# A change to a kernel

A Trainium2 kernel in raw Bass. Each change is traced through the code before it is run; then its result is given, and at the end why.

## The inputs

From the reference program:

~~~python
kernel_name = 'mk_seq_preln_d4_jaxref_r8_61da82'
~~~

The reference program's inputs, by name, type and shape:

~~~text
L0_attn_x: float32 [4, 512, 128]
L0_attn_Wq: float32 [128, 128]
L0_attn_Wk: float32 [128, 128]
L0_attn_Wv: float32 [256, 128]
L0_attn_Wg: float32 [256, 128]
L0_attn_Wgk1: float32 [32, 128]
L0_attn_Wgk2: float32 [128, 32]
L0_attn_bgk2: float32 [128]
L0_attn_Wout: float32 [128, 256]
L0_attn_rms_w: float32 [64]
L0_ffn_w_gate: float32 [16, 128]
L0_ffn_w1_e: float32 [16, 64, 128]
L0_ffn_w3_e: float32 [16, 64, 128]
L0_ffn_w2_e: float32 [16, 128, 64]
L0_ffn_w1_s: float32 [128, 128]
L0_ffn_w3_s: float32 [128, 128]
L0_ffn_w2_s: float32 [128, 128]
L1_attn_q_a: float32 [16, 128, 64]
L1_attn_q_b: float32 [16, 64, 8]
L1_attn_k_a: float32 [16, 128, 64]
L1_attn_k_b: float32 [16, 64, 8]
L1_attn_v_w: float32 [128, 128]
L1_attn_v_b: float32 [128]
L1_attn_o_w: float32 [128, 128]
L1_attn_o_b: float32 [128]
L1_ffn_up: float32 [8, 256, 128]
L1_ffn_gate: float32 [8, 256, 128]
L1_ffn_down: float32 [8, 128, 256]
L1_ffn_router: float32 [8, 128]
L1_ffn_w_up_s: float32 [256, 128]
L1_ffn_w_gate_s: float32 [256, 128]
L1_ffn_w_down_s: float32 [128, 256]
L2_attn_ln1_g: float32 [128]
L2_attn_ln1_b: float32 [128]
L2_attn_ln2_g: float32 [128]
L2_attn_ln2_b: float32 [128]
L2_attn_ca_sub_w: float32 [2, 384, 128]
L2_attn_ca_Wl_w: float32 [1, 2]
L2_attn_ca_W_w: float32 [384, 128]
L2_attn_ca_B_w: float32 [384, 128]
L2_attn_ca_sub_b: float32 [2, 384]
L2_attn_ca_Wl_b: float32 [1, 2]
L2_attn_ca_W_b: float32 [384]
L2_attn_ca_B_b: float32 [384]
L2_attn_cp_sub_w: float32 [2, 128, 128]
L2_attn_cp_Wl_w: float32 [1, 2]
L2_attn_cp_W_w: float32 [128, 128]
L2_attn_cp_B_w: float32 [128, 128]
L2_attn_cp_sub_b: float32 [2, 128]
L2_attn_cp_Wl_b: float32 [1, 2]
L2_attn_cp_W_b: float32 [128]
L2_attn_cp_B_b: float32 [128]
L2_attn_cf_sub_w: float32 [2, 512, 128]
L2_attn_cf_Wl_w: float32 [1, 2]
L2_attn_cf_W_w: float32 [512, 128]
L2_attn_cf_B_w: float32 [512, 128]
L2_attn_cf_sub_b: float32 [2, 512]
L2_attn_cf_Wl_b: float32 [1, 2]
L2_attn_cf_W_b: float32 [512]
L2_attn_cf_B_b: float32 [512]
L2_attn_cm_sub_w: float32 [2, 128, 512]
L2_attn_cm_Wl_w: float32 [1, 2]
L2_attn_cm_W_w: float32 [128, 512]
L2_attn_cm_B_w: float32 [128, 512]
L2_attn_cm_sub_b: float32 [2, 128]
L2_attn_cm_Wl_b: float32 [1, 2]
L2_attn_cm_W_b: float32 [128]
L2_attn_cm_B_b: float32 [128]
L2_ffn_w1_w: float32 [512, 128]
L2_ffn_w1_s: float32 [512]
L2_ffn_w2_w: float32 [512, 128]
L2_ffn_w2_s: float32 [512]
L2_ffn_h1_w: float32 [512, 512]
L2_ffn_h1_s: float32 [512]
L2_ffn_h2_w: float32 [512, 512]
L2_ffn_h2_s: float32 [512]
L2_ffn_w3_w: float32 [128, 512]
L2_ffn_w3_s: float32 [128]
L3_attn_Wq: float32 [1024, 128]
L3_attn_bq: float32 [1024]
L3_attn_Wk: float32 [1024, 128]
L3_attn_bk: float32 [1024]
L3_attn_Wv: float32 [1024, 128]
L3_attn_bv: float32 [1024]
L3_attn_Wo: float32 [128, 1024]
L3_attn_bo: float32 [128]
L3_ffn_wg: float32 [128, 8]
L3_ffn_w1: float32 [8, 128, 512]
L3_ffn_b1: float32 [8, 512]
L3_ffn_w2: float32 [8, 512, 128]
L3_ffn_b2: float32 [8, 128]
~~~

## The kernel

This version passes the check below. Parts that the changes do not touch are left out, as marked.

~~~python
from contextlib import ExitStack
import concourse.bass as bass
from concourse import mybir
import numpy as np
STAGES = (0, 1, 2, 3, 4, 5, 6, 7)
ALU = mybir.AluOpType
ACT = mybir.ActivationFunctionType
AX = mybir.AxisListType
F32 = mybir.dt.float32
F32R = mybir.dt.float32r
BF16 = mybir.dt.bfloat16
U32 = mybir.dt.uint32
P = 128
B, S, D = 4, 512, 128
TPC = S // P
# ... lines 16 to 31 left out
        self.eng, self.sem, self.base, self.total, self.n = eng, sem, base, total, 0
# ... lines 33 to 36 left out
    def wait(self, n=None):
# ... lines 38 to 43 left out
class Shared:
    def __init__(self, nc, ctx, weights, extra):
# ... lines 46 to 49 left out
        self.identb = ctx.enter_context(nc.sbuf_tensor("identb", [P, P], BF16))
        self.mhalf = ctx.enter_context(nc.sbuf_tensor("mhalf", [P, NT], F32))
        self.sems, self.old_sems, self.fresh, self.stale = ExitStack(), ExitStack(), [], []
        order = list(weights.values())
        width = [max([w.shape[1] for w, _ in order[i::2]] or [1]) for i in range(2)]
        self.wbuf = [ctx.enter_context(nc.sbuf_tensor(f"wbuf{i}", [P, width[i]], F32)) for i in range(2)]
        self.wsem = {s: ctx.enter_context(nc.semaphore(f"weights_loaded_{s}")) for s in weights}
        if 3 in weights:
            self.fields_cleared = ctx.enter_context(nc.semaphore("fields_cleared"))
            self.sorted_put = ctx.enter_context(nc.semaphore("sorted_rows_put"))
            self.sorted_stored = ctx.enter_context(nc.semaphore("sorted_y_stored"))
            self.by_expert = nc.dram_tensor("rows_by_expert", [SORT_ROWS, D + 1], F32, kind="Internal").ap()
            self.by_token = nc.dram_tensor("rows_by_token", [T + SORT_TILES * P, D], F32, kind="Internal").ap()
        if 7 in weights:
# ... lines 64 to 69 stand in the diff
        return s
    def stage_over(self):
        self.old_sems.close()
        self.old_sems, self.sems = self.sems, ExitStack()
# ... lines 74 to 76 left out
        out, at = {}, 0
        for name, rows, n in self.weights[stage][1]:
# ... lines 79 to 81 left out
    def spare(self, ctx, name, stage, n):
        order = list(self.weights)
        at = order.index(stage) + 1
# ... lines 85 to 88 left out
        return ctx.enter_context(self.nc.sbuf_tensor(name, [P, n], F32))[:, :]
    def gen(self, w):
        out, at = {}, 0
# ... lines 92 to 95 left out
    def load_weights(self, eng, stage):
        buf = self.wbuf[list(self.weights).index(stage) % 2]
        src = self.weights[stage][0]
        eng.dma_start(buf[:, 0:src.shape[1]], src).then_inc(self.wsem[stage], 16)
# ... lines 100 to 103 left out
        at = order.index(stage) + 1
        if at < len(order):
            self.load_weights(eng, order[at])
class LayerNorm:
    def __init__(self, sh, ctx, tag, ps=None, src=None, keep=None, affine=None, split=False, twice=False):
# ... lines 109 to 113 left out
        self.sh, self.ps, self.keep, self.affine = sh, ps, keep, affine
        self.src = sh.x if src is None else src
        sb = lambda n, shape: ctx.enter_context(nc.sbuf_tensor(f"{tag}_{n}", shape, F32))
        sem = lambda n: sh.sem(f"{tag}_{n}")
        self.stats = sb("ln_stats", [P, NT, 6])
# ... lines 119 to 122 left out
        self.s_eps, self.s_rstd = sem("ln_eps_added"), sem("ln_rstd_done")
        self.s_xn, self.s_T, self.ready = sem("ln_scaled"), sem("ln_transposed"), sem("xnT_ready")
    def xn_tile(self, c, i):
        return self.xn[:, c * TPC + i, :] if self.keep is not None else self.xn[:, c % 2, i, :]
    def vector(self, dve):
        nc = self.sh.nc
        for t in range(NT):
            nc.vector.bn_stats(self.stats[:, t, :], self.src[:, t, :]).then_inc(self.s_stats, 1)
            if t >= 1:
                dve.wait_ge(self.s_stats, t)
                nc.vector.bn_aggr(self.mv[:, t - 1, :], self.stats[:, t - 1, :]).then_inc(self.s_mv, 1)
        dve.wait_ge(self.s_stats, NT)
        nc.vector.bn_aggr(self.mv[:, NT - 1, :], self.stats[:, NT - 1, :]).then_inc(self.s_mv, 1)
        for t in range(NT):
            c, i = divmod(t, TPC)
            if i == 0:
                dve.wait_ge(self.s_rstd, c + 1)
# ... lines 140 to 143 left out
    def stats_of(self, dve, c):
        nc = self.sh.nc
        for t in range(c * TPC, (c + 1) * TPC):
            nc.vector.bn_stats(self.stats[:, t, :], self.src[:, t, :]).then_inc(self.s_stats, 1)
        for t in range(c * TPC, (c + 1) * TPC):
            dve.wait_ge(self.s_stats, t + 1)
            nc.vector.bn_aggr(self.mv[:, t, :], self.stats[:, t, :]).then_inc(self.s_mv, 1)
    def scaled(self, dve, c):
        self.scaled_by(self.sh.nc.vector, dve, c)
    def scaled_by(self, maker, eng, c):
        eng.wait_ge(self.s_rstd, c + 1)
# ... lines 155 to 162 left out
    def low_part_by(self, maker, eng, c):
        cs = slice(c * S, (c + 1) * S)
        eng.wait_ge(self.ready, c + 1)
# ... lines 166 to 171 left out
    def rstd_of(self, pool, c):
# ... lines 173 to 182 left out
        nc.gpsimd.tensor_tensor(self.rstd[:, ts], self.rstd[:, ts], self.sh.mhalf[:, ts],
                                ALU.pow).then_inc(self.s_rstd, 1)
    def turned(self, pe, c, ps=None):
        if ps is None:
            ps = self.ps[c % 2]
            if c >= 2:
                pe.wait_ge(self.ready, c - 1)
# ... lines 190 to 194 left out
    def copied(self, act, c, ps=None):
# ... lines 196 to 207 left out
        last.then_inc(self.ready, 1)
# ... lines 209 to 226 left out
    def scalar(self, which=None):
# ... lines 228 to 234 left out
def ranks(nc, st, rank, s, before, gt, eq, parts=(0, 1, 2)):
# ... lines 236 to 258 left out
def gated_linear_attention(sh, stage, heads=4, dk=32, dv=64, rank=32, gate_norm=32.0, rms_eps=1e-5):
# ... lines 260 to 265 left out
    with ExitStack() as ctx:
        sb = lambda m, shape, dt=F32: ctx.enter_context(nc.sbuf_tensor(f"{tag}_{m}", shape, dt))
        sem = lambda m: sh.sem(f"{tag}_{m}")
        bank = lambda m, n=1: ctx.enter_context(nc.psum_tensor(f"{tag}_{m}", [P, n, S], F32))
        odd = [bank(f"odd_jobs{i}")[:, 0, :] for i in range(2)]
        ps_a, ps_o = bank("pair_products", heads), bank("o", 2)
        ln = LayerNorm(sh, ctx, tag, [ps_o[:, 0, :], ps_o[:, 1, :]])
# ... lines 273 to 290 left out
        zq = sb("scaled_q_by_head", [P, len(low), heads, S // 2])
# ... lines 292 to 306 left out
        s_y, s_x = sem("y_ready"), sem("x_updated")
# ... lines 308 to 314 left out
        by_head = lambda a: a.rearrange("p i (h e) -> p (i h) e", h=heads)
        HALF = heads * W // 2
        def low_place(m, i, k):
            if m == low[0]:
                return ps_a[k:k + W, i, place[m]:place[m] + HALF]
            return ps_a[k:k + W, bank_of[m], i * HALF:(i + 1) * HALF]
# ... lines 321 to 327 stand in the diff
                jobs.append(("b", 1))
            if c + 2 < B:
                jobs += project_jobs(c + 2)
            if c:
                jobs.append(("y", c - 1))
            if c + 1 < B:
                jobs += [("vg", c + 1, i) for i in range(TPC)]
            if c + 2 < B:
                jobs.append(("b", c + 2))
            jobs += [("S", c, i) for i in range(TPC - 1)]
        jobs += [("y", B - 1, 0), ("y", B - 1, 1)]
        part = lambda k: slice(k * TPC * heads // 2, (k + 1) * TPC * heads // 2)
        two = lambda k: slice(k * TPC // 2, (k + 1) * TPC // 2)
        def odd_bank(*job):
            return odd[jobs.index(job) % 2]
        def emptied(job):
            what, c = job[0], job[1]
            if what == "vg":
                return [(s_v, c * TPC + job[2] + 1)]
            if what == "S":
                return [(s_upd, (c * (TPC - 1) + job[2] + 1) * heads)]
            if what in "qk":
                return [(s_qk, 2 * c + "qk".index(what) + 1)]
            return [({"gk": s_gk, "z": s_z, "b": s_bs, "kd": s_kd, "y": s_x}[what], c + 1 + sum(job[2:]))]
        block = ctx.enter_context(nc.Block())
        @block.sync
        def _(sp):
            sh.load_next(sp, stage)
            for c in range(B):
# ... lines 357 to 359 left out
                for h in range(heads):
# ... lines 361 to 363 left out
        def _(pool):
# ... lines 365 to 381 left out
            pool.wait_ge(sh.wsem[stage], 16)
            def exponents(c):
# ... lines 384 to 394 left out
                nc.gpsimd.tensor_tensor(by_chunk(fac[:, LAST, :]),
                                        by_chunk(bc)[:, :, P - 1:P].broadcast_to([P, TPC, P]),
                                        by_chunk(bc), SUB).then_inc(s_expo, 1)
            def weigh_gate(c):
                pool.wait_ge(s_gate, (c + 1) * TPC)
                mine = by_head(gate[:, c % 2, :, :])
                nc.gpsimd.tensor_tensor(mine, mine, w["rms_w"].unsqueeze(1).broadcast_to([P, TPC * heads, dv]),
                                        MUL).then_inc(s_gw, 1)
            def rms(c):
# ... lines 404 to 406 left out
                nc.gpsimd.tensor_tensor(rrms[:, :], ss[:, :], sh.mhalf[:, 0:TPC * heads], ALU.pow).then_inc(s_rms, 1)
# ... lines 408 to 420 left out
                    exponents(c + 2)
                if c + 1 < B:
                    rms(c)
            for k in range(2):
# ... lines 425 to 431 stand in the diff
                    for s, n in emptied(jobs[k - 2]):
                        pe.wait_ge(s, n)
                return odd[k % 2]
            def project(c):
                pe.wait_ge(ln.ready, c + 1)
# ... lines 437 to 456 left out
            def values(c):
                for i in range(TPC):
                    ps = take("vg", c, i)
                    at = c * S + i * P
                    nc.tensor.matmul(ps, sh.xnT[:, at:at + P], w["wvg"], start=True, stop=True).then_inc(s_vg, 1)
            windows_of = [(i, k) for i in range(TPC) for k in range(0, P, W)]
            def same(c):
                pe.wait_ge(s_qk, (c + 1) * 2)
                pe.wait_ge(s_qx[c % 2], (c // 2 + 1) * heads * 16)
# ... lines 466 to 505 left out
            def states(c):
# ... lines 507 to 516 left out
                def carried(i):
                    pe.wait_ge(s_upd, (c * (TPC - 1) + i) * heads)
# ... lines 519 to 552 left out
            def turn_half(k):
                pe.wait_ge(s_og, B + k)
                for i in range(TPC)[two(k)]:
                    for n in range(2):
                        last = nc.tensor.transpose(ps_a[:, n, i * P:(i + 1) * P], og[:, i, n * P:(n + 1) * P], sh.ident[:, :])
                last.then_inc(s_ogT, 1)
            def project_half(k):
                ps = take("y", B - 1, k)
                pe.wait_ge(s_ogTs, 2 * (B + k))
                for i in range(TPC)[two(k)]:
                    for n in range(2):
                        last = nc.tensor.matmul(ps[:, i * P:(i + 1) * P], ogT[:, n, i * P:(i + 1) * P],
                                                w["wout"][:, n * D:(n + 1) * D], start=(i % 2 == 0 and n == 0),
# ... lines 566 to 577 stand in the diff
            pe.wait_ge(ln.ready, B)
            for c in range(B):
                far(c)
                to_end(c)
# ... lines 582 to 590 left out
                if c + 1 < B:
                    values(c + 1)
# ... lines 593 to 600 left out
        def _(act):
            act.wait_ge(sh.wsem[stage], 16)
            nc.scalar.copy(b[:, 0, 0:1], sh.mhalf[:, 0:1])
            def project(c):
# ... lines 605 to 608 left out
                if c >= 2:
                    act.wait_ge(s_qall, c - 1)
                    act.wait_ge(s_round, ROUNDS * (c - 2) + 1)
                    act.wait_ge(s_qx[c % 2], (c // 2) * heads * 16)
# ... lines 613 to 627 left out
            def factors_all(c):
                act.wait_ge(s_bs, c + 1)
                if c >= 2:
                    act.wait_ge(s_upd, (c - 1) * (TPC - 1) * heads)
# ... lines 632 to 637 left out
            def gates(c):
                if c >= 2:
                    act.wait_ge(s_og, c - 1)
                for i in range(TPC):
                    act.wait_ge(s_vg, c * TPC + i + 1)
                    nc.scalar.activation(gate[:, c % 2, i, :], odd_bank("vg", c, i)[:, E:2 * E],
                                         ACT.Silu).then_inc(s_gate, 1)
# ... lines 645 to 677 left out
            def turned_half(k):
# ... lines 679 to 681 left out
                at = slice(k * S // 2, (k + 1) * S // 2)
                for n in range(2):
                    nc.scalar.copy(ogT[:, n, at], ps_a[:, n, at]).then_inc(s_ogTs, 1)
            ln.copied(act, 0)
# ... lines 686 to 695 stand in the diff
            ln.copied(act, 3)
            factors(0, range(4, NF))
            softplus(1)
            for c in range(B):
# ... lines 700 to 715 left out
                if c + 1 < B:
                    gates(c + 1)
# ... lines 718 to 724 left out
        def _(dve):
# ... lines 726 to 742 left out
            def gate_input(c):
                dve.wait_ge(s_zp, c + 1)
                nc.vector.tensor_tensor(by_chunk(z[:, :]), by_chunk(odd_bank("z", c)),
                                        w["bgk2"].unsqueeze(1).broadcast_to([P, TPC, P]), ADD).then_inc(s_z, 1)
# ... lines 747 to 755 left out
            def scaled(c, levels):
                q, k = qT[:, c % 2, :], kT[:, c % 2, :]
                for n in levels:
                    dve.wait_ge(s_fac, c * NF + n + 1)
                    if n == 0:
                        dve.wait_ge(s_qk, (c + 1) * 2)
                        dve.wait_ge(s_qx[c % 2], (c // 2 + 1) * heads * 16)
# ... lines 763 to 816 left out
            def values(c):
                if c >= 2:
                    dve.wait_ge(s_st, (c - 1) * (TPC - 1))
                for i in range(TPC):
                    dve.wait_ge(s_gate, c * TPC + i + 1)
                    nc.vector.tensor_copy(v[:, c % 2, i, :], odd_bank("vg", c, i)[:, 0:E]).then_inc(s_v, 1)
            def update(c, i):
                n = c * (TPC - 1) + i
                dve.wait_ge(s_inc, n + 1)
                if n:
                    dve.wait_ge(s_st, n)
                    dve.wait_ge(s_upd, n * heads)
# ... lines 829 to 847 left out
            def gated(c):
# ... lines 849 to 851 left out
                nc.vector.tensor_tensor(by_head(og[:, :, :]),
                                        ps_o[:, :, :].rearrange("p k (i h e) -> p (k i h) e", h=heads, e=dv),
                                        rrms[:, :].unsqueeze(2).broadcast_to([P, TPC * heads, dv]), MUL).then_inc(s_on, 1)
# ... lines 855 to 857 left out
            def residual(c):
                dve.wait_ge(s_y, c + 1)
                nc.vector.tensor_tensor(sh.x[:, tiles(c), :], sh.x[:, tiles(c), :],
                                        odd_bank("y", c).rearrange("p (t d) -> p t d", t=TPC), ADD).then_inc(s_x, 1)
# ... lines 862 to 868 left out
            def gated_half(k):
# ... lines 870 to 873 left out
                nc.vector.tensor_tensor(by_head(og[:, two(k), :]), ps_o[:, k, :].rearrange("p (a e) -> p a e", e=dv),
                                        rrms[:, part(k)].unsqueeze(2).broadcast_to([P, TPC * heads // 2, dv]),
# ... lines 876 to 878 left out
                                        MUL).then_inc(s_og, 1)
            def residual_half(k):
                dve.wait_ge(s_y, B + k)
                ts = slice((B - 1) * TPC + k * TPC // 2, (B - 1) * TPC + (k + 1) * TPC // 2)
# ... lines 883 to 903 stand in the diff
            log_decay(1)
            for c in range(B):
                near_level(c, low[0])
                if c:
# ... lines 908 to 921 left out
                if c + 1 < B:
                    values(c + 1)
# ... lines 924 to 935 left out
def route_groups(nc, st, part, s, comb, before, gt, eq, small, groups=4, top_groups=2, top=4):
# ... lines 937 to 979 left out
def routed_ffn(sh, stage, n_exp, f_exp, f_shared, score_func, route, part_steps):
# ... lines 981 to 987 left out
    with ExitStack() as ctx:
        sb = lambda n, shape, dt=F32: ctx.enter_context(nc.sbuf_tensor(f"{tag}_{n}", shape, dt))
        sem = lambda n: sh.sem(f"{tag}_{n}")
        bank = lambda n, shape=(P, S), dt=F32: ctx.enter_context(nc.psum_tensor(f"{tag}_{n}", list(shape), dt))
# ... lines 992 to 997 left out
        ln = LayerNorm(sh, ctx, tag, [ps_comb[0], ps_yT], split=True)
# ... lines 999 to 1016 left out
        before = sb("before", [P, 4, 4], BF16)
        gt = sb("gt", [P, TPC, 4, 4], BF16)
        eq = sb("eq", [P, TPC, 4, 4], BF16)
        s_pick, s_sel, s_before, s_zero = sem("pick_made"), sem("sel_made"), sem("before_made"), sem("parts_cleared")
# ... lines 1021 to 1026 left out
        s_down, s_yT, s_turned, s_x = sem("down_done"), sem("yT_copied"), sem("y_turned"), sem("x_updated")
# ... lines 1028 to 1075 left out
        def _(pe):
            pe.wait_ge(sh.wsem[stage], 16)
            def logits(first, n):
                pe.wait_ge(ln.ready, first + n)
# ... lines 1080 to 1084 left out
            def gate_up(n):
# ... lines 1086 to 1099 left out
                if u >= n_shared:
                    if n == n_shared:
                        pe.wait_ge(s_sel, 1)
                    if n == 2:
                        pe.wait_ge(ln.ready, B - 1)
# ... lines 1105 to 1108 left out
            def turn_parts(c):
# ... lines 1110 to 1112 left out
                if c >= 2:
                    pe.wait_ge(s_x, c - 1)
# ... lines 1115 to 1117 left out
            def down(n):
                c, u = divmod(n, units)
                pe.wait_ge(s_lo, n + 1)
                if n == 0:
                    pe.wait_ge(ln.ready, B)
# ... lines 1123 to 1158 left out
        def _(act):
            act.wait_ge(sh.wsem[stage], 16)
# ... lines 1161 to 1197 left out
        def _(dve):
            nc.vector.memset(parts_wide[:, :, :], 0.0).then_inc(s_zero, 1)
# ... lines 1200 to 1207 left out
            def update(c):
                dve.wait_ge(s_turned, c + 1)
                nc.vector.tensor_tensor(sh.x[:, tiles(c), :], sh.x[:, tiles(c), :],
                                        ps_route[:, :].rearrange("p (t d) -> p t d", t=TPC), ALU.add).then_inc(s_x, 1)
# ... lines 1212 to 1218 left out
            nc.vector.tensor_copy(sel[:, :, :].rearrange("p u f -> p (u f)").rearrange("p (e f) -> p e f", e=n_exp),
                                  pick[:, :].unsqueeze(2).broadcast_to([P, n_exp, f_exp])).then_inc(s_sel, 1)
            ln.stats_of(dve, 3)
            dve.wait_ge(s_zero, 1)
# ... lines 1223 to 1252 left out
def sorted_ffn(sh, stage, n_exp=8, f_exp=256, f_shared=256):
# ... lines 1254 to 1263 left out
    sh.until_generated = ExitStack()
# ... lines 1265 to 1268 left out
    with ExitStack() as ctx:
        sb = lambda m, shape, dt=F32: ctx.enter_context(nc.sbuf_tensor(f"{tag}_{m}", shape, dt))
        sem = lambda m: sh.sem(f"{tag}_{m}")
        bank = lambda m: ctx.enter_context(nc.psum_tensor(f"{tag}_ps_{m}", [P, S], F32))
# ... lines 1273 to 1278 left out
        ln = LayerNorm(sh, ctx, tag, ps_t, keep=xn[:, :, 0:D])
        ones, tri = sb("ones", [P, P], BF16), sb("tri", [P, P], BF16)
        before = sb("before", [P, n_exp, n_exp])
# ... lines 1282 to 1299 left out
        rows, rowsT = sb("rows", [P, RING, D + 1]), sb("rowsT", [P, 3, P])
# ... lines 1301 to 1310 left out
        s_zero, s_whi, s_wlo = sem("w_cleared"), sem("w_stacked_hi_ready"), sem("w_stacked_lo_ready")
# ... lines 1312 to 1316 left out
        s_sdown, s_x = sem("shared_down_done"), sem("x_updated")
# ... lines 1318 to 1320 left out
        s_down, s_y, s_placed, s_out = sem("down_done"), sem("y_ready"), sem("places_ready"), sh.sorted_stored
# ... lines 1322 to 1388 left out
        def _(pe):
# ... lines 1390 to 1421 left out
            def shared_down(c):
# ... lines 1423 to 1425 left out
                else:
                    pe.wait_ge(*((s_x, c) if c else (s_idx, B - 1)))
# ... lines 1428 to 1474 left out
            def down(j):
# ... lines 1476 to 1478 left out
                else:
                    pe.wait_ge(*((s_idx, B), (s_x, EARLY))[j])
# ... lines 1481 to 1503 left out
        def _(act):
# ... lines 1505 to 1523 left out
            act.wait_ge(sh.wsem[nxt], 16)
# ... lines 1525 to 1547 left out
            act.wait_ge(s_zero, 2)
# ... lines 1549 to 1551 left out
        def _(dve):
# ... lines 1553 to 1599 left out
            def add_shared(c):
                dve.wait_ge(s_sdown, c + 1)
                nc.vector.tensor_tensor(sh.x[:, tiles(c), :], sh.x[:, tiles(c), :],
                                        ps_y[:, :].rearrange("p (t d) -> p t d", t=TPC), ALU.add).then_inc(s_x, 1)
# ... lines 1604 to 1667 left out
            dve.wait_ge(s_x, B)
            for c in range(B):
                dve.wait_ge(s_back[c], 16)
                nc.vector.tensor_tensor(sh.x[:, tiles(c), :], sh.x[:, tiles(c), :], back[:, tiles(c), :],
                                        ALU.add).then_inc(s_x, 1)
def ternary_ffn(sh, stage, hid=512):
    nc, w, tag = sh.nc, sh.w(stage), f"s{stage}"
    n = hid // P
    with ExitStack() as ctx:
        sb = lambda m, shape, dt=F32: ctx.enter_context(nc.sbuf_tensor(f"{tag}_{m}", shape, dt))
        sem = lambda m: sh.sem(f"{tag}_{m}")
        bank = lambda m, shape=(P, S): ctx.enter_context(nc.psum_tensor(f"{tag}_{m}", list(shape), F32))
        ps_a = [bank(f"a{i}") for i in range(2)]
# ... lines 1681 to 1683 left out
        ln = LayerNorm(sh, ctx, tag, ps_t, split=True)
# ... lines 1685 to 1696 left out
        s_y, s_x = sem("y_summed"), sem("x_updated")
# ... lines 1698 to 1739 left out
        def _(pe):
            pe.sem_inc(s_p1, 1)
            pe.sem_inc(s_y, 1)
            pe.wait_ge(sh.wsem[stage], 16)
            ln.turned(pe, 0)
            for c in range(B):
# ... lines 1746 to 1784 left out
                pe.wait_ge(s_x, 1 + c)
# ... lines 1786 to 1793 left out
        def _(act):
            act.wait_ge(sh.wsem[stage], 16)
# ... lines 1796 to 1798 left out
            for c in range(B):
# ... lines 1800 to 1807 left out
                for s_sum, first, ps, out, scale, s_out in ((s_p1, 1, ps_a, h1, w["h1_s"], s_h1),
                                                            (s_p2, 0, ps_b, h2, w["h2_s"], s_h2)):
                    for f in range(n):
# ... lines 1811 to 1813 left out
                        nc.scalar.activation(out[:, f, :], ps[f % 2][:, :], ACT.Gelu,
                                             scale=scale[:, f:f + 1]).then_inc(s_out, 1)
        @block.vector
        def _(dve):
            dve.sem_inc(s_h0, 1)
            dve.sem_inc(s_x, 1)
            ln.stats_of(dve, 0)
            ln.scaled(dve, 0)
            dve.wait_ge(sh.wsem[stage], 16)
# ... lines 1823 to 1826 left out
            ln.stats_of(dve, 1)
            def high(i, k):
                nc.vector.tensor_copy(hi[i][:, k, :], (h0, h1)[i][:, k, :]).then_inc(s_hi[i], 1)
            for c in range(B):
# ... lines 1831 to 1846 left out
                if c + 2 < B:
                    ln.stats_of(dve, c + 2)
                dve.wait_ge(s_y, 1 + c + 1)
                nc.vector.tensor_tensor(sh.x[:, tiles(c), :], sh.x[:, tiles(c), :], ps_y[0][:, :, :],
                                        ALU.add).then_inc(s_x, 1)
# ... lines 1852 to 1857 stand in the diff
    if u < 8:
        return [(u - 4, 0, 0), (u - 4, 2, P)]
    return [(u - 8, 1, 0)]
def score_units(r):
# ... lines 1862 to 1894 left out
        at = plan.index(item) + 1
# ... lines 1896 to 1902 left out
def causal_attention(sh, stage, ctx, ln, probs, p1, p2, po, pm, wst, qk_bias, s_wst, wv, wo, v_bias, o_bias, scale,
                     before_scalar, before_vector, before_tensor, clear_gpsimd, hs=None, s_hs=None, make_hs=None):
    nc, tag = sh.nc, f"s{stage}"
    SLOTS = 3
    sb = lambda m, shape, dt=F32: ctx.enter_context(nc.sbuf_tensor(f"{tag}_{m}", shape, dt))
    sem = lambda m: sh.sem(f"{tag}_{m}")
    stacks = [sb("q_stack", [P, SLOTS, S], F32R), sb("k_stack", [P, SLOTS, S], F32R)]
    low = sb("low_rows_hi", [P, 2, S], F32R)
    row, row24 = sb("row_number", [P, 1], mybir.dt.int32), sb("row_part", [P, 1])
    sel, one = sb("low_rows", [P, 2]), sb("max_row", [P, 1])
# ... lines 1913 to 1919 stand in the diff
    o = sb("o", [P, TPC, D])
    oT = sb("oT", [P, S])[:, :]
    s_row, s_mask, s_ones, s_wide = sem("row_numbers"), sem("mask_made"), sem("ones_made"), sem("max_cleared")
    s_setup = sem("setup_steps")
    s_proj, s_low, s_stack = sem("qk_projected"), sem("low_rows_hi_done"), sem("stack_ready")
    s_v, s_v32 = sem("v_projected"), sem("v_in_sbuf")
    s_max, s_neg, s_maxT, s_sub = sem("scores_for_max"), sem("max_done"), sem("max_transposed"), sem("max_in_stack")
    s_sc, s_exp, s_cut, s_pv = sem("scores_less_max"), sem("exp_done"), sem("probs_ready"), sem("pv_done")
    s_oq, s_turn = sem("o_quad_in_sbuf"), sem("o_quad_transposed")
    s_rec, s_norm = sem("recip_done"), sem("o_normalised")
    s_oT, s_oTs, s_y, s_x = sem("o_transposed"), sem("oT_in_sbuf"), sem("y_ready"), sem("x_updated")
    s_bias = sem("o_bias_added")
# ... lines 1932 to 1938 stand in the diff
        if what in "qk":
            return s_stack, 2 * n + "qk".index(what) + 1
        return {"maxT": s_sub, "v": s_v32, "oT": s_oTs, "y": s_x}[what], n + 1
    @block.sync
# ... lines 1943 to 1945 left out
    def _(pool):
# ... lines 1947 to 1962 left out
        pool.wait_ge(sh.wsem[stage], 16)
        resid = sh.x if hs is None else hs
        def add_bias(c):
            pool.wait_ge(ln.s_xn if s_hs is None else s_hs, (c + 1) * TPC)
            ts = slice(c * TPC, (c + 1) * TPC)
            nc.gpsimd.tensor_tensor(resid[:, ts, :], resid[:, ts, :],
                                    o_bias.unsqueeze(1).broadcast_to([P, TPC, D]), ALU.add).then_inc(s_bias, 1)
# ... lines 1970 to 1999 left out
        if hs is not None:
            for c in range(B):
                ts = slice(c * TPC, (c + 1) * TPC)
                pool.wait_ge(s_x, c + 1)
                nc.gpsimd.tensor_tensor(sh.x[:, ts, :], sh.x[:, ts, :], hs[:, ts, :], ALU.add)
    @block.tensor
    def _(pe):
        pe.wait_ge(sh.wsem[stage], 16)
# ... lines 2008 to 2022 left out
        def values(item):
            c = item[1]
            odd_bank(item)
            for i in range(TPC):
                last = nc.tensor.matmul(pm[:, i * P:(i + 1) * P], sh.xnT[:, c * S + i * P:c * S + (i + 1) * P], wv,
                                        start=True, stop=True)
            last.then_inc(s_v, 1)
        def scores_for_max(q, u):
# ... lines 2031 to 2041 stand in the diff
            q = item[1]
            odd_bank(item)
            pe.wait_ge(s_neg, UNITS * (q + 1))
            for i in range(TPC):
                last = nc.tensor.transpose(pm[:, i * P:(i + 1) * P],
                                           wide[:, q % 2, i, :, :].rearrange("p x r -> p (x r)"), sh.ident[:, :])
            last.then_inc(s_maxT, 1)
        def scores_less_max(q, r):
            n = EXPS * q + r
            if r == 0:
# ... lines 2052 to 2059 stand in the diff
                                        stacks[0][rows, q % SLOTS, j * P:S], start=True, stop=True)
            last.then_inc(s_sc, 1)
        def pv(q, j):
            c, g = divmod(q, QUADS)
# ... lines 2064 to 2092 left out
        for item in plan:
            if item[0] in ("q", "k"):
                project(item)
            elif item[0] == "v":
                pe.wait_ge(s_ones, 2)
                values(item)
# ... lines 2099 to 2106 left out
            elif item[0] == "turn":
                turn(item[1])
            elif item[0] == "oT":
                turn_out(item)
# ... lines 2111 to 2116 stand in the diff
        before_scalar(act)
        act.wait_ge(s_setup, SETUP)
        for item in plan:
            if item[0] in ("q", "k"):
# ... lines 2121 to 2127 left out
            elif item[0] == "ln":
                ln.copied(act, item[1], turned_in[item[1]])
            elif item[0] == "exp_done":
# ... lines 2131 to 2135 left out
                if r < 4:
                    nc.scalar.activation(probs[:, q % 2, r, :], p2[n % 2][:, :], ACT.Exp, scale=scale).then_inc(s_exp, 1)
                else:
                    half = slice((r - 4) * S, (r - 3) * S)
                    nc.scalar.activation(probs[:, q % 2, 4, half].rearrange("p (b n) -> p b n", b=2),
                                         p2[n % 2][:, :].rearrange("p (b n) -> p b n", b=2)[:, :, 0:2 * P],
# ... lines 2142 to 2149 left out
    def _(dve):
# ... lines 2151 to 2172 left out
        dve.wait_ge(sh.wsem[stage], 16)
        set_bias()
        st.end()
        ln.stats_of(dve, 2)
        before_vector(dve)
        ln.low_part(dve, 0)
        ln.stats_of(dve, 3)
        resid = sh.x if hs is None else hs
        for item in plan:
            if item[0] == "rows":
                ln.scaled(dve, item[1])
            elif item[0] in ("q_stack", "k_stack"):
# ... lines 2185 to 2187 left out
                nc.vector.scalar_tensor_tensor(out=stacks[k][:, q % SLOTS, :], in0=pm[:, :], scalar=bias[:, k, g:g + 1],
                                               in1=low[:, k, :].bitcast(F32), op0=ALU.add,
                                               op1=ALU.subtract).then_inc(s_stack, 1)
            elif item[0] == "v_done":
# ... lines 2192 to 2195 left out
                nc.vector.tensor_tensor(v32[:, c % 2, :, :, 0:HD8],
                                        pm[:, :].rearrange("p (i h d) -> p i h d", i=TPC, h=H8),
                                        v_bias.rearrange("p (h d) -> p h d", h=H8).unsqueeze(1).broadcast_to(
                                            [P, TPC, H8, HD8]), ALU.add).then_inc(s_v32, 1)
            elif item[0] == "max":
# ... lines 2201 to 2203 left out
                    dve.wait_ge(s_mask, 2)
                    dve.wait_ge(s_wide, 1)
                dve.wait_ge(s_max, m + 1)
                if u == 0 and q >= 2:
# ... lines 2208 to 2214 stand in the diff
                last.then_inc(s_neg, 1)
            elif item[0] == "less":
                q = item[1]
                dve.wait_ge(s_maxT, q + 1)
                rows = stacks[0][:, q % SLOTS, :]
                nc.vector.tensor_tensor(rows, rows.bitcast(F32), pm[:, :], ALU.subtract).then_inc(s_sub, 1)
            elif item[0] == "norm":
# ... lines 2222 to 2229 left out
                nc.vector.tensor_tensor(
                    o[:, :, 32 * g:32 * g + 32].rearrange("p t (x d) -> p t x d", x=4), quad[:, :, :, 0:HD8],
                    recip[:, :, :].unsqueeze(3).broadcast_to([P, TPC, 4, HD8]), ALU.mult).then_inc(s_norm, 1)
            elif item[0] == "y_done":
# ... lines 2234 to 2237 left out
                nc.vector.tensor_tensor(resid[:, ts, :], resid[:, ts, :],
                                        pm[:, :].rearrange("p (t d) -> p t d", t=TPC), ALU.add).then_inc(s_x, 1)
def low_rank_attention(sh, stage):
    nc, w, tag = sh.nc, sh.w(stage), f"s{stage}"
    R = 64
    with ExitStack() as ctx:
        bank = lambda m, shape=(P, S): ctx.enter_context(nc.psum_tensor(f"{tag}_{m}", list(shape), F32))
        p1 = [bank(f"for_max{i}") for i in range(2)]
        p2 = [bank(f"scores{i}", (P, 1024)) for i in range(2)]
        po, pm = bank("pv"), bank("odd_jobs")
        wst = [ctx.enter_context(nc.sbuf_tensor(f"{tag}_w_stacked_{m}", [P, 2, H8, 4, HD8], F32R)) for m in ("hi", "lo")]
        s_zero, s_prod, s_whi, s_wlo = (sh.sem(f"{tag}_{m}") for m in ("w_cleared", "factors_multiplied", "weff_hi_ready",
                                                                       "weff_lo_ready"))
        ln = LayerNorm(sh, ctx, tag, p1, split=True)
# ... lines 2252 to 2263 left out
        def factors_scalar(act):
            ln.copied(act, 0)
            act.wait_ge(s_zero, 2)
            for k in range(2):
                act.wait_ge(s_prod, k + 1)
                nc.scalar.copy(wst[0][:, k, :, 0:3, :], p2[k][:, 0:D].rearrange("p (h d) -> p h d", h=H8).unsqueeze(
                    2).broadcast_to([P, H8, 3, HD8])).then_inc(s_whi, 1)
# ... lines 2271 to 2277 left out
        def clear_gpsimd(pool):
            for part in wst:
                nc.gpsimd.memset(part[:, :, :, 3, :].bitcast(F32), 0.0).then_inc(s_zero, 1)
# ... lines 2281 to 2286 left out
def generated_attention(sh, stage):
    nc, w, tag = sh.nc, sh.w(stage), f"s{stage}"
    with ExitStack() as ctx:
        bank = lambda m, shape=(P, S): ctx.enter_context(nc.psum_tensor(f"{tag}_{m}", list(shape), F32))
        sem = lambda m: sh.sem(f"{tag}_{m}")
        p1 = [bank(f"for_max{i}") for i in range(2)]
        p2 = [bank(f"scores{i}", (P, 1024)) for i in range(2)]
        po, pm = bank("pv"), bank("odd_jobs")
        ln = LayerNorm(sh, ctx, tag, p1, affine=(w["ln1_g"], w["ln1_b"]), split=True, twice=True)
# ... lines 2296 to 2322 left out
def generated_mlp(sh, stage, hid=512):
# ... lines 2324 to 2326 left out
    with ExitStack() as ctx:
        sb = lambda m, shape, dt=F32: ctx.enter_context(nc.sbuf_tensor(f"{tag}_{m}", shape, dt))
        sem = lambda m: sh.sem(f"{tag}_{m}")
        bank = lambda m, shape=(P, S): ctx.enter_context(nc.psum_tensor(f"{tag}_{m}", list(shape), F32))
# ... lines 2331 to 2333 left out
        ln = LayerNorm(sh, ctx, tag, ps_t, src=sh.hs, affine=(w["ln2_g"], w["ln2_b"]))
        h = sb("h", [P, 4, S])
        s_h, s_gelu, s_y, s_x, s_bias = (sem("h_summed"), sem("h_ready"), sem("y_summed"), sem("x_updated"),
# ... lines 2337 to 2339 left out
        def _(pool):
            for c in range(B):
                ln.rstd_of(pool, c)
            for c in range(B):
                pool.wait_ge(ln.s_xn, (c + 1) * TPC)
                ts = slice(c * TPC, (c + 1) * TPC)
                nc.gpsimd.tensor_tensor(sh.x[:, ts, :], sh.x[:, ts, :],
                                        gen["cm_b"].unsqueeze(1).broadcast_to([P, TPC, D]), ALU.add).then_inc(s_bias, 1)
        @block.tensor
        def _(pe):
            pe.sem_inc(s_y, 1)
            ln.turned(pe, 0)
            for c in range(B):
                pe.wait_ge(ln.ready, c + 1)
# ... lines 2354 to 2359 left out
                pe.wait_ge(s_x, 1 + c)
# ... lines 2361 to 2381 left out
        def _(dve):
            dve.sem_inc(s_x, 1)
# ... lines 2384 to 2388 left out
            for c in range(B):
                dve.wait_ge(s_bias, c + 1)
                dve.wait_ge(s_y, 1 + c + 1)
                nc.vector.tensor_tensor(sh.x[:, tiles(c), :], sh.x[:, tiles(c), :], ps_y[0][:, :, :],
                                        ALU.add).then_inc(s_x, 1)
# ... lines 2394 to 2396 left out
        sh.hs = ctx.enter_context(nc.sbuf_tensor("hs", [P, NT, D], F32))
# ... lines 2398 to 2424 left out
def full_attention(sh, stage, heads=16, dh=64):
    nc, w, tag = sh.nc, sh.w(stage), f"s{stage}"
    PAIRS, NV = heads // 2, 2 * TPC
    SLOTS = 3
    WEIGHTS = ("wq", "wk", "wv")
    with ExitStack() as ctx:
        sb = lambda m, shape, dt=F32: ctx.enter_context(nc.sbuf_tensor(f"{tag}_{m}", shape, dt))
        sem = lambda m: sh.sem(f"{tag}_{m}")
        bank = lambda m, n=1: ctx.enter_context(nc.psum_tensor(f"{tag}_{m}", [P, n, S], F32))
        pj = [bank(f"odd_jobs{i}")[:, 0, :] for i in range(2)]
        p1, p2 = bank("for_max", 2), bank("scores", 2)
        both = bank("pv_and_sums", 2)
        po, ps_sum = both[:, 0, :], both[:, 1, :]
        ln = LayerNorm(sh, ctx, tag)
# ... lines 2439 to 2458 left out
        s_max, s_neg, s_maxT = sem("scores_for_max"), sem("max_done"), sem("max_transposed")
# ... lines 2460 to 2463 left out
        s_y, s_x, s_bias = sem("y_summed"), sem("x_updated"), sem("o_bias_added")
# ... lines 2465 to 2492 left out
        def _(pool):
            def add_bias(c):
# ... lines 2495 to 2497 left out
                nc.gpsimd.tensor_tensor(sh.x[:, ts, :], sh.x[:, ts, :],
                                        bo[:, :].unsqueeze(1).broadcast_to([P, TPC, D]), ALU.add).then_inc(s_bias, 1)
# ... lines 2500 to 2505 left out
            pool.wait_ge(sh.wsem[stage], 16)
# ... lines 2507 to 2533 left out
        def _(pe):
            pe.wait_ge(sh.wsem[stage], 16)
# ... lines 2536 to 2544 left out
            for item in plan:
# ... lines 2546 to 2566 left out
                elif what == "max":
# ... lines 2568 to 2570 left out
                    if g or j > 1:
                        pe.wait_ge(s_neg, TPC * g + j - (g == 0))
# ... lines 2573 to 2579 left out
                elif what == "maxT":
                    g = item[1]
                    ps = odd_bank(item)
                    pe.wait_ge(s_neg, TPC * (g + 1))
# ... lines 2584 to 2603 left out
                elif what == "pv":
# ... lines 2605 to 2611 left out
                    if j == 0 and not g:
                        pe.wait_ge(s_neg, TPC)
# ... lines 2614 to 2619 left out
                elif what == "sum":
# ... lines 2621 to 2624 left out
                    if not g:
                        pe.wait_ge(s_neg, TPC)
# ... lines 2627 to 2639 left out
        def _(act):
# ... lines 2641 to 2644 left out
            for item in plan:
# ... lines 2646 to 2672 left out
                elif what == "sc":
# ... lines 2674 to 2678 left out
                    nc.scalar.activation(probs[:, g % 2, j, :, :], p2[:, :, :], ACT.Exp, scale=dh ** -0.5).then_inc(s_exp, 1)
        @block.vector
        def _(dve):
            for item in plan:
# ... lines 2683 to 2690 left out
                elif what == "scaled":
# ... lines 2692 to 2695 left out
                    if item[1] == 0:
# ... lines 2697 to 2699 left out
                        nc.vector.tensor_copy(pick[:, :], any_of[:, :].broadcast_to([P, P])).then_inc(s_const, 1)
                    if item[1] == 0:
                        dve.wait_ge(sh.wsem[stage], 16)
# ... lines 2703 to 2712 left out
                elif what == "max":
# ... lines 2714 to 2719 left out
                    nc.vector.tensor_reduce(negmax[:, g % 2, :, j], max_bank(g, j)[:, :, :], AX.X, ALU.max, negate=True).then_inc(s_neg, 1)
# ... lines 2721 to 2735 left out
                elif what == "out":
# ... lines 2737 to 2740 left out
                    nc.vector.tensor_tensor(sh.x[:, t, :], sh.x[:, t, :], pj[fills[item] % 2][:, 0:D],
                                            ALU.add).then_inc(s_x, 1)
def dispatched_ffn(sh, stage, n_exp=8, hid=512, top=2):
# ... lines 2744 to 2750 left out
    with ExitStack() as ctx:
        sb = lambda m, shape, dt=F32: ctx.enter_context(nc.sbuf_tensor(f"{tag}_{m}", shape, dt))
        sem = lambda m: sh.sem(f"{tag}_{m}")
        bank = lambda m: ctx.enter_context(nc.psum_tensor(f"{tag}_{m}", [P, S], F32))
# ... lines 2755 to 2762 left out
        ln = LayerNorm(sh, ctx, tag, ps_t, keep=xn[:, :, 0:D])
# ... lines 2764 to 2772 left out
        before = sb("before", [P, n_exp, n_exp])
# ... lines 2774 to 2792 left out
        rows = sb("rows", [P, 3, n_slot, ROW])
# ... lines 2794 to 2808 left out
        s_out, s_x = [sem(f"y_stored{i}") for i in range(2)], sem("x_steps")
# ... lines 2810 to 2833 left out
        def _(pool):
# ... lines 2835 to 2859 left out
            for e in range(n_exp):
                pool.wait_ge(s_placed, e + 1)
                pool.wait_ge(s_y, e + 1)
                for i in range(n_slot):
                    nc.gpsimd.indirect_dma_start(outs, bass.IndirectOffsetOnAxis(ap=place_i[:, e % 2, i:i + 1], axis=0),
                                                 y[:, e % 2, i, :], None).then_inc(s_out[e % 2], 16)
        @block.tensor
        def _(pe):
            pe.wait_ge(sh.wsem[stage], 16)
            def route(c):
                logits = ps_route[c % 2][:, 0:TPC * n_exp].rearrange("p (t e) -> p t e", t=TPC)
                pe.wait_ge(ln.ready, c + 1)
# ... lines 2872 to 2937 left out
        def _(act):
            act.wait_ge(sh.wsem[stage], 16)
# ... lines 2940 to 2957 left out
        def _(dve):
# ... lines 2959 to 3046 left out
            n_first = slot_first[:, :].unsqueeze(2).broadcast_to([P, n_exp, n_slot])
            at.then(nc.vector.tensor_tensor(second[:, :, :], slot[:, :].unsqueeze(1).broadcast_to([P, n_exp, n_slot]),
# ... lines 3049 to 3051 left out
            for e in range(n_exp):
                dve.wait_ge(s_rows[e % 3], 16 * (e // 3 + 1))
                if e >= 2:
                    dve.wait_ge(s_out[e % 2], 16 * n_slot * (e // 2))
# ... lines 3056 to 3058 left out
                nc.vector.tensor_tensor(y[:, e % 2, :, :], ps_y[e % 2][:, :].rearrange("p (t d) -> p t d", t=n_slot),
                                        b2[:, e * D:(e + 1) * D].unsqueeze(1).broadcast_to([P, n_slot, D]),
                                        ALU.add).then_inc(s_y, 1)
            at.end()
            for n, u in enumerate(g * GROUP + i for g in groups for i in range(GROUP)):
                if u % GROUP == 0:
                    dve.wait_ge(s_back[u // GROUP], 16)
                if u >= NT:
                    dve.wait_ge(s_x, n - GROUP + 1)
                nc.vector.scalar_tensor_tensor(out=sh.x[:, u % NT, :], in0=back[:, u, :], scalar=gate[:, u:u + 1],
                                               in1=sh.x[:, u % NT, :], op0=ALU.mult, op1=ALU.add).then_inc(s_x, 1)
ROUTE_DISPATCH_STEPS = 96
def program(nc, x_in, weights, extra, out):
# ... lines 3072 to 3087 stand in the diff
                for n, m in enumerate((sh.ident, sh.identb)):
                    nc.gpsimd.memset(m[:, :], 0.0).then_inc(s_zero, 1)
                    pool.wait_ge(s_zero, n + 1)
                    nc.gpsimd.affine_select(out=m[:, :], in_=m[:, :], compare_op=ALU.not_equal, fill=1.0,
                                            base=0, pattern=[[-1, P]], channel_multiplier=1).then_inc(s_id, 1)
        for stage in weights:
            RUN[stage](sh, stage)
            sh.stage_over()
        with nc.Block() as block:
            @block.sync
            def _(sp):
                for c in range(B):
                    sp.dma_start(out[c].rearrange("(t p) d -> p t d", p=P),
                                 sh.x[:, c * TPC:(c + 1) * TPC, :]).then_inc(s_out, 16)
                sp.wait_ge(s_out, 16 * B)
# ... lines 3103 to 3179 left out
def kernel(**inputs):
# ... lines 3181 to 3185 left out
    x_in = nc.dram_tensor("x_in", [B, S, D], F32, kind="ExternalInput").ap()
    extra = {}
    for stage in STAGES:
# ... lines 3189 to 3196 left out
        at, table = 0, []
# ... lines 3198 to 3202 left out
        weights[stage] = (nc.dram_tensor(f"w{stage}", list(packed.shape), F32, kind="ExternalInput").ap(), table)
# ... lines 3204 to 3206 left out
~~~

## The check

Each version is built for the chip and then run in the instruction-level simulator with its race detector on. The run must end, and the outputs must be finite and agree with the reference within bounds. A version can fail by a data race, a semaphore race, a deadlock, NaN or inf, wrong values, a read of memory that it has not written, or a refusal by the build. The simulator fills memory that was never written with NaN and refuses most reads of bytes that still belong to an earlier tile. The race detector takes semaphore waits and drains, with what follows from them, as order. Queue order serves between TensorE's matmuls and transposes, except in the row-tile case below; on another engine it does not order a compute instruction's write after an earlier compute instruction's read, whatever the distance. It also counts as data races, when nothing orders them, two engines on one PSUM bank and 32-partition quadrant, reads included; two matmuls from different row tiles of one tiling mode into one bank and quadrant; and two Pool instructions in which different Q7 cores both read or both write the same 16 partitions, the cores being counted from each operand's start partition. A wait on an engine's compute instruction covers its earlier compute instructions. Most reads of SBUF or PSUM bytes last written under another tensor's name are refused, padding included.

## Change 1, to the kernel above

~~~diff
--- before.py
+++ after.py
@@ -64,6 +64,10 @@
             self.slots_cleared = ctx.enter_context(nc.semaphore("slots_cleared"))
             self.disp = nc.dram_tensor("dispatched", [SLOTS7 + 2 * T, D + 1], F32, kind="Internal").ap()
             self.outs = nc.dram_tensor("expert_rows", [2 * T + SLOTS7, D], F32, kind="Internal").ap()
+    def spare_products(self, bank, n):
+        for _ in range(n):
+            self.nc.tensor.matmul(bank, self.identb[:, :],
+                                  self.identb[:, :].unsqueeze(1).broadcast_to([P, TPC, P]), start=True, stop=True)
     def sem(self, name):
         s = self.sems.enter_context(self.nc.semaphore(name))
         self.fresh.append(s)
@@ -321,7 +325,7 @@
         jobs = []
         def project_jobs(c):
             return [(m, c) for m in ("gk", "q", "z", "k")]
-        jobs += project_jobs(0) + [("vg", 0, i) for i in range(TPC)] + [("b", 0)] + project_jobs(1)
+        jobs += project_jobs(0) + [("b", 0)] + [("vg", 0, i) for i in range(TPC)] + project_jobs(1)
         for c in range(B):
             jobs.append(("kd", c))
             if c == 0:
@@ -425,7 +429,10 @@
                 rms_half(k)
         @block.tensor
         def _(pe):
-            pe.wait_ge(sh.wsem[stage], 16)
+            unused = ps_a[:, heads - 1, :]
+            sh.spare_products(unused, 10)
+            pe.wait_ge(ln.s_rstd, 1)
+            sh.spare_products(unused, 2)
             def take(*job):
                 k = jobs.index(job)
                 if k >= 2:
@@ -566,12 +573,15 @@
                                                 stop=(n == 1), skip_group_check=True)
                 last.then_inc(s_y, 1)
             ln.turned(pe, 0)
+            sh.spare_products(unused, 2)
+            pe.wait_ge(sh.wsem[stage], 16)
             project(0)
             ln.turned(pe, 1)
-            values(0)
+            sh.spare_products(unused, 5)
             pe.wait_ge(s_const, 5)
             sums(0)
             same(0)
+            values(0)
             project(1)
             for c in range(2, B):
                 ln.turned(pe, c)
@@ -686,10 +696,10 @@
             project(0)
             ln.copied(act, 1)
             softplus(0)
-            gates(0)
             sums(0)
             factors_all(0)
             factors(0, range(2))
+            gates(0)
             project(1)
             factors(0, range(2, 4))
             ln.copied(act, 2)
@@ -883,21 +893,24 @@
                 nc.vector.tensor_tensor(sh.x[:, ts, :], sh.x[:, ts, :],
                                         odd_bank("y", B - 1, k).rearrange("p (t d) -> p t d", t=TPC)[:, two(k), :],
                                         ADD).then_inc(s_x, 1)
-            ln.stats_of(dve, 0)
+            def stats(c):
+                dve.wait_ge(sh.x_loaded[c], 16)
+                ln.stats_of(dve, c)
+            stats(0)
             ln.scaled(dve, 0)
-            ln.stats_of(dve, 1)
+            stats(1)
             make_masks()
             dve.wait_ge(sh.wsem[stage], 16)
             ln.scaled(dve, 1)
             gate_input(0)
             for c in range(2, B):
-                ln.stats_of(dve, c)
+                stats(c)
             log_decay(0)
-            values(0)
             for c in range(2, B):
                 ln.scaled(dve, c)
             near_first(0)
             scaled(0, range(2))
+            values(0)
             gate_input(1)
             scaled(0, range(2, NL))
             scaled_all(0)
@@ -1852,6 +1865,7 @@
 QUADS = H8 // 4
 UNITS = 12
 EXPS = 6
+EARLY_UNITS = 20
 def max_units(u):
     if u < 4:
         return [(u, TPC - 1, 0)]
@@ -1913,7 +1927,7 @@
     bias, low_bias = sb("qk_bias", [P, 2, QUADS]), sb("low_rows_bias", [P, 2, QUADS])
     v32 = sb("v_and_one", [P, 2, TPC, H8, 32])
     mask = sb("mask_qk", [P, S])
-    junk = sb("masked_scores", [P, 2, S], BF16)
+    junk = sb("masked_scores", [P, 4, S], BF16)
     wide = sb("max_wide", [P, 2, TPC, 4, 32])
     oq = sb("o_quad", [P, S])
     recip = sb("recip", [P, TPC, 4])
@@ -1932,7 +1946,14 @@
     SETUP = 6 + 4
     plan = causal_plan()
     odd = [item for item in plan if item[0] in ("q", "k", "maxT", "v", "oT", "y")]
-    turned_in = [None, p2[0][:, 0:S], p2[0][:, S:2 * S], p2[1][:, 0:S]]
+    turned_in = [None, p2[0][:, 0:S], p2[0][:, S:2 * S], p2[0][:, 0:S]]
+    ring = [p1[0], p1[1], p2[1][:, 0:S], p2[1][:, S:2 * S]]
+    def unit_bank(m):
+        return ring[m % 4] if m < EARLY_UNITS else p1[m % 2]
+    def bank_last_read(m):
+        if m < EARLY_UNITS:
+            return m - 3
+        return m - 3 if m < EARLY_UNITS + 2 else m - 1
     block = ctx.enter_context(nc.Block())
     def emptied(item):
         what, n = item[0], item[1]
@@ -2031,11 +2052,11 @@
             m = UNITS * q + u
             if u == 0:
                 pe.wait_ge(s_stack, 2 * q + 2)
-            if m >= 2:
-                pe.wait_ge(s_neg, m - 1)
+            if bank_last_read(m) > 0:
+                pe.wait_ge(s_neg, bank_last_read(m))
             for x, i, at in max_units(u):
                 rows, n = slice(32 * x, 32 * x + 32), (i + 1) * P
-                last = nc.tensor.matmul(p1[m % 2][:, at:at + n], stacks[0][rows, q % SLOTS, i * P:n],
+                last = nc.tensor.matmul(unit_bank(m)[:, at:at + n], stacks[0][rows, q % SLOTS, i * P:n],
                                         stacks[1][rows, q % SLOTS, 0:n], start=True, stop=True)
             last.then_inc(s_max, 1)
         def max_transposes(item):
@@ -2052,8 +2073,10 @@
                 pe.wait_ge(s_sub, q + 1)
             if n >= 2:
                 pe.wait_ge(s_exp, n - 1)
+            elif n == 0:
+                pe.wait_ge(ln.ready, B)
             else:
-                pe.wait_ge(ln.ready, 3 + n)
+                pe.wait_ge(s_neg, EARLY_UNITS)
             for x, j, at in score_units(r):
                 rows = slice(32 * x, 32 * x + 32)
                 last = nc.tensor.matmul(p2[n % 2][:, at:at + S - j * P], stacks[1][rows, q % SLOTS, j * P:(j + 1) * P],
@@ -2111,6 +2134,8 @@
             elif item[0] == "y":
                 project_out(item)
             elif item[0] == "ln":
+                if item[1] == 3:
+                    pe.wait_ge(ln.ready, 2)
                 ln.turned(pe, item[1], turned_in[item[1]])
     @block.scalar
     def _(act):
@@ -2208,7 +2233,7 @@
                     dve.wait_ge(s_maxT, q - 1)
                 for x, i, at in max_units(u):
                     n = (i + 1) * P
-                    last = nc.vector.tensor_tensor_reduce(out=junk[:, m % 2, at:at + n], in0=p1[m % 2][:, at:at + n],
+                    last = nc.vector.tensor_tensor_reduce(out=junk[:, m % 4, at:at + n], in0=unit_bank(m)[:, at:at + n],
                                                           in1=mask[:, S - n:S], scale=1.0, scalar=-3.0e38,
                                                           op0=ALU.add, op1=ALU.max,
                                                           accum_out=wide[:, q % 2, i, x, 24:25])
@@ -3072,16 +3097,15 @@
     with ExitStack() as ctx:
         sh = Shared(nc, ctx, weights, extra)
         sem = lambda n: ctx.enter_context(nc.semaphore(n))
-        s_x, s_zero, s_id, s_half, s_out = (sem("x_loaded"), sem("ident_cleared"), sem("ident_made"),
-                                            sem("mhalf_made"), sem("x_stored"))
+        s_zero, s_id, s_half, s_out = sem("ident_cleared"), sem("ident_made"), sem("mhalf_made"), sem("x_stored")
+        sh.x_loaded = [sem(f"x_loaded{c}") for c in range(B)]
         with nc.Block() as block:
             @block.sync
             def _(sp):
                 for c in range(B):
                     sp.dma_start(sh.x[:, c * TPC:(c + 1) * TPC, :],
-                                 x_in[c].rearrange("(t p) d -> p t d", p=P)).then_inc(s_x, 16)
+                                 x_in[c].rearrange("(t p) d -> p t d", p=P)).then_inc(sh.x_loaded[c], 16)
                 sh.load_weights(sp, list(weights)[0])
-                sp.wait_ge(s_x, 16 * B)
             @block.gpsimd
             def _(pool):
                 nc.gpsimd.memset(sh.mhalf[:, :], -0.5).then_inc(s_half, 1)
~~~

### Trace

**Step 1. Hunks in order.**
- `spare_products`: n matmuls of `identb` by a broadcast `identb` into a given bank.
- `jobs`: `("b", 0)` moves ahead of `vg 0,*`, so the parity of `odd` changes for those five.
- PE in stage GLA: 10 + 2 spare products, a wait on `ln.s_rstd`, the `wsem` wait moved later, 2 and 5 more spare products, and `values(0)` moved after `same(0)`.
- ACT: `gates(0)` after `factors(0, range(2))`.
- DVE: `stats(c)` waits on `sh.x_loaded[c]`, and `values(0)` follows `scaled(0, range(2))`.
- Causal attention: `EARLY_UNITS`, `junk` with 4 slots, chunk 3 turned in `p2[0][:, 0:S]`, a four-bank `ring`, new waits in `scores_for_max`, `scores_less_max` and the `ln` item.
- Program: four `x_loaded` semaphores, and the final SP wait is gone.

**Step 2. Who reads `sh.x` without the removed wait?**
Chunk c is loaded with `.then_inc(sh.x_loaded[c], 16)`. DVE does `dve.wait_ge(sh.x_loaded[c], 16)` and then `stats_of`. Each semaphore has one DMA, so 16 means that chunk has landed; the Trainium skill's DMA page says only the full 16 shows this. `ln.scaled` reads x on the same DVE queue after the stats of its chunk: 0 after `stats(0)`, 1 after `stats(1)`, 2 and 3 after the loop over `stats(c)`. Residual writes are DVE too and come later. Pool's `rstd_of` works from the statistics. Later stages lie behind block ends that follow these waits. This rests on GLA being the first stage; the `RUN` table is left out. Three more semaphores are a small growth, but the total cannot be formed.

**Step 3. Spare products: operands.**
The stationary operand is [128,128] bf16, the moving one [128,4,128] with a zero step, 512 columns, and the output `ps_a[:, 3, :]` is [128,512] fp32, exactly one bank. That is legal for TensorE: SBUF in, PSUM out. Whether the builder minds a 3-D moving operand against a 2-D output is not printed; the element counts agree.

Is `identb` complete? Pool writes it in the opening block by memset, a wait on `s_zero`, then `affine_select`. No line waits on `s_id` in the printed part. The block's end must order it. The stages reuse SBUF and PSUM under new names from block to block, which also needs a completing boundary. Its code is not printed, so this stays a small doubt.

**Step 4. Spare products: bank 3 of `ps_a`.**
The 10, 2, 2 and 5 products all come before `same(0)` on PE. Until then printed PE code writes `odd` banks and `ps_o`. Nothing printed reads bank 3 before pair products exist. Later PE writes follow in queue order. The spare matmuls use the full array, so they are no second row tile of the 32-row mode. `start=True` leaves the bits set, which harms only a later group without a start; the matmuls of `same` are left out, but a kernel's first one should start its own group. The banks are 2 + 4 + 2 = 8, unchanged.

**Step 5. `pe.wait_ge(ln.s_rstd, 1)` and the later `wsem` wait.**
Chain: `stats(0)` on DVE, `rstd_of(pool, 0)`, then `s_rstd` 1. None of it needs PE. `ln.turned(pe, 0)` uses `ident` and xn, no weights; `project(0)` follows the `wsem` wait. Closed.

**Step 6. Job order by hand.**
New indices: gk0 0, q0 1, z0 2, k0 3, b0 4, vg0..3 5 to 8, gk1 9, q1 10. PE takes them as project(0), `sums(0)`, `values(0)`, project(1): the same order. Waits: b0 on z0 (`s_z` 1); vg0 on k0 (`s_qk` 2); vg1 on b0 (`s_bs` 1); vg2 on `s_v` 1; vg3 on `s_v` 2; gk1 on `s_v` 3; q1 on `s_v` 4. In a vg bank ACT reads first and DVE waits on `s_gate`, so the two do not meet, and `s_v` covers both. From index 9 on nothing moves.

**Step 7. Does the move deadlock?**
PE `values(0)` needs ACT `gates(0)` and DVE `values(0)`. ACT reaches `gates(0)` after `factors(0, range(2))`, exactly where it formerly reached `project(1)`. DVE reaches `values(0)` after `scaled(0, range(2))`, just before `gate_input(1)`, which needs PE's `project(1)`. In the old program ACT's point had to be reached with PE no further than the start of `project(1)`. Could it have needed that project's first products? ACT had not emptied gk1 yet, so z1 could not come; q1 has its consumer in ACT's `project(1)`. So ACT's point did not rely on them, and DVE's waits up to its point ask for nothing of `project(1)`. Pool's `weigh_gate(0)` waits for `s_gate` 4; if it stood before `exponents(0)` there would be a cycle through `factors`. Its place is left out.

**Step 8. Ring of score banks.**
m = 0..3: p1[0], p1[1], p2[1] low, p2[1] high, no `s_neg` wait. m = 4 waits for 1, unit 0 reduced. m = 19 waits for 16, unit 15. m = 20 goes to p1[0], last used by 16, and waits for 17. m = 21 goes to p1[1], last used by 17, waits for 18. m = 22 waits for 21, unit 20. All exact. DVE reads `unit_bank(m)`, the same function, and neighbouring units are in different 2 KiB banks. Row tiles sharing a bank are separated by these waits.

`junk[:, m % 4]`: unit m overwrites unit m-4's output. DVE's `s_max` m+1 follows PE's wait of m-3, which covers unit m-4; at m = 22 the wait of 21 covers 18. The growth is 2 KiB per partition; the total cannot be formed.

**Step 9. p2 against its other users.**
Chunk 3 is turned in `p2[0][:, 0:S]`, last holding chunk 1. `pe.wait_ge(ln.ready, 2)` means copies 0 and 1 are complete. `low_part` takes no bank argument, so it does not reread it. Factor products in `p2[k][:, 0:D]` are read to make the weight stacks; the q and k projections need both stacks, and unit 0 waits for `s_stack` 2. So unit 2 in p2[1] comes after them.

n = 0 uses p2[0] after `ln.ready` 4, all copies. n = 1 uses p2[1] after `s_neg` 20, all ring units. n = 2 waits for `s_exp` 1, n = 3 for 2.

**Step 10. Are 20 units issued before n = 1, and `ln` 3 before n = 0?**
If the plan held fewer, PE would wait for ever. The old n = 1 wait for ready 4 puts `ln` 3 before n = 1 only. `causal_plan` is left out. The number 20 is 12 + 8, all of q = 0 and eight units of q = 1, consistent with a plan that runs one quad ahead. No printed line contradicts it, and none proves it.

**Step 11. Weighing.**
No printed line yields a fault. The riskiest new access is the score unit in p2[1] beside `scores_less_max` n = 1, closed by `pe.wait_ge(s_neg, EARLY_UNITS)` provided the plan issues 20 units first. Next come the unseen plan (deadlock), Pool's `weigh_gate` place, and SBUF space. The forecast is a pass.

Verdict before the run: it passes the check (chance of passing: 76 in 100).

### Result

The version passed the check.

## Why change 1 passed

A near version failed with a data race:

~~~text
RaceCondition: Single-core race (core 0)
WRITE(s2_masked_scores) without proper synchronization with prior op WRITE(s2_masked_scores) which is DVE instruction #601, but this WRITE is only synchronized with DVE instructions through #600.
[cut]
~~~

From that version to this one:

~~~diff
--- before.py
+++ after.py
@@ -1928,5 +1928,5 @@
     v32 = sb("v_and_one", [P, 2, TPC, H8, 32])
     mask = sb("mask_qk", [P, S])
-    junk = sb("masked_scores", [P, 2, S], BF16)
+    junk = sb("masked_scores", [P, 4, S], BF16)
     wide = sb("max_wide", [P, 2, TPC, 4, 32])
     oq = sb("o_quad", [P, S])
@@ -2234,5 +2234,5 @@
                 for x, i, at in max_units(u):
                     n = (i + 1) * P
-                    last = nc.vector.tensor_tensor_reduce(out=junk[:, m % 2, at:at + n], in0=unit_bank(m)[:, at:at + n],
+                    last = nc.vector.tensor_tensor_reduce(out=junk[:, m % 4, at:at + n], in0=unit_bank(m)[:, at:at + n],
                                                           in1=mask[:, S - n:S], scale=1.0, scalar=-3.0e38,
                                                           op0=ALU.add, op1=ALU.max,
~~~

The place most easily broken is the scratch output `junk`. Relaxing PE's wait on `s_neg` from m-1 to m-3 (`return m - 3`) also removes an order that DVE's own writes used.

DVE starts unit m after `dve.wait_ge(s_max, m + 1)`. That carries what PE's matmul m had waited for, so DVE's units 0 to m-4 are known complete.

With `junk[:, m % 2, ...]`, unit m overwrites the slot of unit m-2, which the m-3 wait does not cover. With `junk[:, m % 4, ...]` and four slots, it overwrites unit m-4, which is exactly covered: m = 4 waits for 1 (unit 0), m = 20 for 17 (unit 16), m = 21 for 18 (unit 17). m = 22 waits for 21, beyond the needed unit 18.

The near version has two slots, and its message names a WRITE against a WRITE of `s2_masked_scores`. Likely the pair is unit 2 against unit 0: PE at m = 2 has no `s_neg` wait, so DVE is covered only through work before unit 0. The message does not name the units.

That DVE queue order does not order two writes comes from the message; the printed check states it for a write after a read.

In the old kernel two slots were safe because PE waited for m-1, which covers unit m-2.

On a chip. No chip run of this version is shown, and a pass in the simulator leaves that open.

The trace in hindsight. Step 8 decided it: it recounted the ring waits and tied `junk[:, m % 4` to unit m-4. The near version confirms that two slots are too few under the relaxed wait. Step 11 ranked the p2[1] access as riskiest instead; no run shows that one failing.

Step 1 is false in one point: it says the parity in `odd` changes for five jobs. `("b", 0)` moves from index 8 to 4 and keeps its parity; only the four `vg` jobs of chunk 0, from 4 to 7 before and 5 to 8 now, change bank. Step 6 uses the right indices, so nothing later depends on the slip.

Step 3 (completeness of `identb`, the 3-D moving operand), step 7 (place of `weigh_gate`), step 8 (SBUF total) and step 10 (`causal_plan` issuing 20 units before n = 1, and `ln` 3 before n = 0) rested on left-out lines or a guess. The pass settles them for the simulator and build: no refusal, no deadlock, no race. Step 2 also assumed the first stage, and step 9 the stack waits of the projections; the pass raises no objection to either.

To carry over. When a cross-engine wait is relaxed to deepen a PSUM ring, recount every other buffer that the consumer rotates under that wait, scratch outputs nobody reads included. Its slot count must reach back at least as far as the relaxed wait does, unless another wait of the consumer or an explicit drain covers the earlier write.
